# A change to a kernel

A Trainium2 kernel in raw Bass. Each change is traced through the code before it is run; then its result is given, and at the end why.

## The kernel

This version passes the check below. Parts that the changes do not touch are left out, as marked.

~~~python
from contextlib import ExitStack
import concourse.bass as bass
from concourse import mybir
F32 = mybir.dt.float32
F32R = mybir.dt.float32r
U32 = mybir.dt.uint32
I32 = mybir.dt.int32
ALU = mybir.AluOpType
ACT = mybir.ActivationFunctionType
AX = mybir.AxisListType
P = 128
EPS = 1e-5
# ... lines 13 to 18 left out
def graph_attention_and_routed_experts(nc, x, adjT, w_sa, w_saT, w_gcn, a_cols, attn_cols,
                                       attn_bias, gcn_bias, gate_w, routing_bias, w_ffn, hidden, out):
    NTOK, D = out.shape
    NT = x.shape[0] // P
    NPAD = NT * P
    LAST = NTOK - (NT - 1) * P
    KD = D // P
    NE = gate_w.shape[1]
    NEXP = NE + 1
    CHUNKS = hidden_chunks(hidden)
    NC = len(CHUNKS)
    PIECES = [2 * KD * w + D for w in CHUNKS]
    WCOLS = sum(PIECES)
    AT = [sum(PIECES[:j]) for j in range(NC)]
    LOW_DVE = list(range(0, NC, 4))
    LOW_POOL = [j for j in range(NC) if j % 4]
    EVEN, ODD = (NC + 1) // 2, NC // 2
    WIDE = 3
    SHARED = [WIDE] * (NT // WIDE) + ([NT % WIDE] if NT % WIDE else [])
    NSH = len(SHARED)
    BLOCK = WIDE * P
# ... lines 40 to 44 left out
    XS_TILES = MAX_ROUTED + WIDE
    MAXB = NT
    PW = D + 1 + NE
# ... lines 48 to 56 stand in the diff
    sums = nc.dram_tensor("token_sums", [NPAD + P, D], F32, kind="Internal").ap()
    with ExitStack() as ctx:
        def sem(name):
            return ctx.enter_context(nc.semaphore(name))
        def sb(name, shape, dt=F32):
            return ctx.enter_context(nc.sbuf_tensor(name, shape, dt))
        xres = sb("xres", [P, NT, D])
        xn = sb("xn", [P, NT, PW])
        ident = sb("ident", [P, P])
# ... lines 66 to 68 left out
        gatew = sb("gatew", [P, KD, NE])
# ... lines 70 to 102 left out
        stats = sb("stats", [P, NT, 6])
        mv = sb("mv", [P, NT, 2])
        rstd = sb("rstd", [P, NT])
# ... lines 106 to 112 left out
        node = gsb("node", [P, NT, D + 1])
# ... lines 114 to 116 left out
        xT2 = gsb("xT2", [P, 3, KD, P])
# ... lines 118 to 120 left out
        att = gsb("att", [P, NT, 2])
        rows = ExitStack()
        def rsb(name, shape, dt=F32):
            return rows.enter_context(nc.sbuf_tensor(name, shape, dt))
        xnTh = rsb("xnTh", [P, KD, NPAD], F32R)
        xnTl = rsb("xnTl", [P, KD, NPAD], F32R)
# ... lines 127 to 129 left out
        cv = rsb("cv", [P, KD, 6])
        wsT = rsb("wsT", [P, KD, D])
        ac = rsb("ac", [P, KD, 2])
        srep = rsb("srep", [P, 2, P])
        rows.close()
        e_sb = gsb("e_sb", [P, NT, NPAD])
# ... lines 136 to 143 left out
        xg = esb("xg", [P, WIDE, PW])
        xTf = esb("xTf", [P, KD, BLOCK])
        xTh = esb("xTh", [P, KD, BLOCK], F32R)
        xTl = esb("xTl", [P, KD, BLOCK], F32R)
        hid = esb("hid", [P, 2, BLOCK])
        hh = esb("hh", [P, 2, BLOCK], F32R)
        hl = esb("hl", [P, 2, BLOCK], F32R)
        ysb = esb("ysb", [P, WIDE, D])
        meta = esb("meta", [P, WIDE, PW - D])
        dest = esb("dest", [P, WIDE], U32)
        wcol = esb("wcol", [P, WIDE])
        experts.close()
        ps = [ctx.enter_context(nc.psum_tensor(f"bank{i}", [P, 512], F32)) for i in range(8)]
        A_BANK, B_BANK, Y_BANK, X_BANK = (0, 2), (1, 3), (4, 5, 6), 7
        x_in, par_in, adj_in, late_in = sem("x_in"), sem("par_in"), sem("adj_in"), sem("late_in")
        const_set, masks, numbers = sem("const_set"), sem("masks"), sem("numbers")
        dve_step = sem("dve_step")
        var_ready, std_ready = sem("var_ready"), sem("std_ready")
        xn1_ready, xnT_psum, xnTh_ready, xnT_ready = (
            sem("xn1_ready"), sem("xnT_psum"), sem("xnTh_ready"), sem("xnT_ready"))
        u_psum, u_ready, cwh_ready, cw_ready = sem("u_psum"), sem("u_ready"), sem("cwh_ready"), sem("cw_ready")
        node_psum, node_act, node_dve = sem("node_psum"), sem("node_act"), sem("node_dve")
        srep_ready, srow_psum, srow_ready = sem("srep_ready"), sem("srow_psum"), sem("srow_ready")
        score_v, score_w, score_e, e_ready = sem("score_v"), sem("score_w"), sem("score_e"), sem("e_ready")
        xb_psum, xb_ready = sem("xb_psum"), sem("xb_ready")
        att_sum, att_ready = sem("att_sum"), sem("att_ready")
        xa_psum, z_ready, gn_ready = sem("xa_psum"), sem("z_ready"), sem("gn_ready")
        xn2_ready, xT2_psum, xT2_ready = sem("xn2_ready"), sem("xT2_psum"), sem("xT2_ready")
        gate_psum, gate_read, chosen_ready, pos_psum = (
            sem("gate_psum"), sem("gate_read"), sem("chosen_ready"), sem("pos_psum"))
        counts_ready, slots_ready = sem("counts_ready"), sem("slots_ready")
        gshift, gexp_ready = sem("gshift"), sem("gexp_ready")
        adj_free = sem("adj_free")
        rows_filled = sem("rows_filled")
        stage_in = [sem(f"stage_in{i}") for i in range(STAGE)]
        high_dve, high_act, low_dve, low_pool = sem("high_dve"), sem("high_act"), sem("low_dve"), sem("low_pool")
        x_loaded, xT_psum, xTf_ready, xTh_ready, xT_ready = (
            sem("x_loaded"), sem("xT_psum"), sem("xTf_ready"), sem("xTh_ready"), sem("xT_ready"))
        gate_done, up_done, silu_done, h_done = sem("gate_done"), sem("up_done"), sem("silu_done"), sem("h_done")
        hh_ready, hl_ready, down_done = sem("hh_ready"), sem("hl_ready"), sem("down_done")
        meta_read, meta_ready, pos_read = sem("meta_read"), sem("meta_ready"), sem("pos_read")
        y_taken, y_stored, out_stored = sem("y_taken"), sem("y_stored"), sem("out_stored")
# ... lines 186 to 191 stand in the diff
        def low_wait_before(eng, e, j):
            done, mine = (low_pool, LOW_POOL) if j % 4 else (low_dve, LOW_DVE)
            eng.wait_ge(done, (e - 1) * len(mine) + (mine.index(j) + 1))
# ... lines 195 to 199 left out
        def stage_wait(eng, e, j):
            uses = len(range(j % STAGE, NC, STAGE))
            eng.wait_ge(stage_in[j % STAGE], e * (16 * uses) + 16 * (j // STAGE + 1))
        def piece(buf, j):
            return buf[:, AT[j]:AT[j] + PIECES[j]]
        def raw(j):
# ... lines 206 to 211 stand in the diff
        def load_words(eng, name):
            word = [eng.alloc_register(f"{name}_word{i}") for i in range(WORDS)]
            for i, w in enumerate(word):
                eng.reg_load(w, words_i[0:1, i:i + 1])
            regs = (word, *(eng.alloc_register(f"{name}_{what}") for what in ("odd", "more", "more_now")))
            take_digit(eng, regs)
            return regs
        def take_digit(eng, regs):
# ... lines 220 to 224 left out
            for i, w in enumerate(word):
# ... lines 226 to 229 left out
        def go_on(eng, regs):
            _, _, more_next, more_now = regs
# ... lines 232 to 234 left out
            return eng.snap(regs[1], min_val=0, max_val=1) > 0
        def blocks_more(eng, regs):
            return eng.snap(regs[3], min_val=0, max_val=MAXB // 2)
# ... lines 238 to 244 stand in the diff
            sp.dma_start(ac[:, :, :], a_cols.rearrange("(k p) n -> p k n", p=P)).then_inc(par_in, 16)
            sp.dma_start(cv[:, :, 0:4], attn_cols.rearrange("(k p) n -> p k n", p=P)).then_inc(par_in, 16)
            sp.dma_start(gatew[:, :, :], gate_w.rearrange("(k p) n -> p k n", p=P)).then_inc(par_in, 16)
            sp.dma_start(adj_sb[:, :, :], adjT.rearrange("(n p) i -> p n i", p=P)).then_inc(adj_in, 16)
            sp.dma_start(gbias[:, :], gcn_bias.partition_broadcast(P)).then_inc(late_in, 16)
            sp.dma_start(abias[:, :], attn_bias.partition_broadcast(P)).then_inc(late_in, 16)
            sp.dma_start(rbias[:, :], routing_bias.partition_broadcast(P)).then_inc(late_in, 16)
            sp.wait_ge(numbers, 9 + PER_WORD)
            for r, n in FILLS:
                sp.dma_start(xs[r * P:(r + n) * P, :].rearrange("(q p) d -> p q d", p=P),
                             fill[:, :].unsqueeze(1).to_broadcast([P, n, PW])).then_inc(rows_filled, 16)
            sp.dma_start(sums[NPAD:NPAD + P, :], fill[:, 0:D]).then_inc(y_stored, 16)
            sp.wait_ge(rows_filled, 16 * len(FILLS))
            sp.wait_ge(y_stored, 16)
            sp.wait_ge(adj_free, 1)
            def load_expert(e):
                for j in range(NC):
                    if j >= STAGE:
                        low_wait(sp, e, j - STAGE)
                    elif not (isinstance(e, int) and e == 0):
                        low_wait_before(sp, e, before(j, STAGE))
                    src = w_ffn[e, :, AT[j]:AT[j] + PIECES[j]] if isinstance(e, int) else \
                        w_ffn[bass.ds(e, 1), :, AT[j]:AT[j] + PIECES[j]].rearrange("e p n -> (e p) n")
                    sp.dma_start(raw(j), src).then_inc(stage_in[j % STAGE], 16)
# ... lines 269 to 272 left out
            sp.wait_ge(counts_ready, 1)
# ... lines 274 to 276 left out
            sp.wait_ge(rows_moved, all_added)
# ... lines 278 to 280 left out
            sp.wait_ge(out_stored, 16)
        @block.gpsimd
        def _(pool):
            pool.memset(ident[:, :], 0.0).then_inc(const_set, 1)
# ... lines 285 to 299 left out
            pool.tensor_copy(xn[:, :, D], iota_n[:, :]).then_inc(numbers, 1)
# ... lines 301 to 309 left out
            def split_low(e, p, j):
                high_wait(pool, e, j)
                pool.tensor_tensor(piece(WL[p], j), raw(j), piece(WH[p], j).bitcast(F32),
                                   ALU.subtract).then_inc(low_pool, 1)
# ... lines 314 to 317 left out
            for n in range(NT):
                r = LAST if n == NT - 1 else P
                for k in range(TOPK):
                    pool.indirect_dma_start(
                        out=xs[:, :], out_offset=bass.IndirectOffsetOnAxis(ap=slot_i[0:r, k, n:n + 1], axis=0),
                        in_=xn[0:r, n, :], in_offset=None).then_inc(rows_moved, 16)
# ... lines 324 to 329 left out
            def add_rows(size):
                for t in range(size):
# ... lines 332 to 335 left out
                    pool.indirect_dma_start(
                        out=sums[:, :], out_offset=bass.IndirectOffsetOnAxis(ap=dest[:, t:t + 1], axis=0),
# ... lines 338 to 356 left out
                expert(q * 2 + 1, 0)
                expert(q * 2 + 2, 1)
            expert(NEXP - 2, 0)
# ... lines 360 to 373 stand in the diff
                act.wait_ge(srow_psum, cdiv(c + w, P))
                act.activation(srow[:, c:c + w], ps[b][:, 0:w], ACT.Copy).then_inc(srow_ready, 1)
            for n in range(NT):
                act.wait_ge(node_psum, n + 1)
                act.activation(node[:, n, 0:D], ps[3 + n % 2][:, 0:D], ACT.Copy)
                act.activation(node_adj[:, n, 0:D], ps[3 + n % 2][:, D:2 * D], ACT.Copy).then_inc(node_act, 1)
# ... lines 380 to 382 left out
            act.wait_ge(srow_ready, 3)
            act.wait_ge(node_dve, NT)
            def score(n):
                act.activation(e_sb[:, n, :], srow[:, :], ACT.Identity, bias=scol[:, n, 3:4]).then_inc(score_v, 1)
            score(0)
            for n in range(NT):
# ... lines 389 to 391 left out
                act.activation(e_sb[:, n, :], e_sb[:, n, :], ACT.Exp, scale=-1.0).then_inc(score_e, 1)
                act.wait_ge(xb_psum, n + 1)
                act.activation(xb[:, n, :], ps[3 + n % 2][:, 0:D + 2], ACT.Copy).then_inc(xb_ready, 1)
# ... lines 395 to 415 stand in the diff
                    act.activation(xTf[:, :, 0:2 * P], ps[X_BANK][:, :].rearrange("p (k t) -> p k t", k=KD),
                                   ACT.Copy).then_inc(xTf_ready, 1)
                else:
                    act.activation(xTf[:, :, 2 * P:BLOCK], ps[X_BANK][:, 0:KD * P].rearrange("p (k t) -> p k t", k=KD),
# ... lines 420 to 425 stand in the diff
                act.dma_start(sums[first_row:first_row + size * P, :].rearrange("(q p) d -> p q d", p=P),
                              ysb[:, 0:size, :]).then_inc(y_stored, 16)
            def compute(g, t, size, prep, first=False, rows_next=True, regs=None):
                if rows_next:
# ... lines 430 to 432 left out
                    load_rows(t + size)
                n = size * P
                def high(c):
                    act.wait_ge(h_done, g * NC + (c + 1))
                    if c >= 2:
                        act.wait_ge(down_done, g * NC + (c - 1))
                    elif not first:
                        act.wait_ge(down_done, g * NC)
                    r = CHUNKS[c]
                    act.activation(hh[0:r, c % 2, 0:n], hid[0:r, c % 2, 0:n], ACT.Copy).then_inc(hh_ready, 1)
                for c in range(NC):
                    if c == 2 and isinstance(g, int) and g:
                        store_own(g - 1)
                    act.wait_ge(gate_done, g * NC + (c + 1))
                    if c >= 2:
                        act.wait_ge(hl_ready, g * NC + (c - 1))
                    elif not first:
                        act.wait_ge(hl_ready, g * NC)
                    r = CHUNKS[c]
                    act.activation(hid[0:r, c % 2, 0:n], ps[A_BANK[c % 2]][0:r, 0:n], ACT.Silu).then_inc(silu_done, 1)
# ... lines 453 to 456 left out
                    for j in pieces_at(c, prep):
                        if j % 2:
                            split_high(prep[0], prep[1], j)
                    take_x = TAKE_X_FIRST if first else TAKE_X
                    if first and c == 4:
                        act.wait_ge(gshift, 1)
                        act.activation(top[:, :, 0:TOPK], top[:, :, 0:TOPK], ACT.Exp).then_inc(gexp_ready, 1)
                    if c == take_x[0]:
                        act.wait_ge(xT_ready, g * KD + KD)
                        take_xT(g + 1, 0)
                    if c == take_x[1]:
                        take_xT(g + 1, 1)
                act.wait_ge(up_done, g * NC + NC)
                act.wait_ge(xTf_ready, g * 2 + 4)
                high_xT(0)
# ... lines 472 to 482 stand in the diff
                compute(g, NT - size, size, (1, 1) if g == NSH - 2 else None, first=g == 0,
                        rows_next=g == NSH - 1)
            store_own(NSH - 1)
# ... lines 486 to 513 left out
        def _(dve):
            steps = [0]
            def link(ins):
# ... lines 517 to 545 stand in the diff
                dve.tensor_copy(scol[:, n, :], ps[5 + n % 2][:, 2:6]).then_inc(node_dve, 1)
                dve.wait_ge(node_dve, n + 1)
                if n >= 2:
                    dve.wait_ge(srow_psum, n - 1)
                dve.tensor_copy(srep[:, n % 2, :], scol[:, n, 2:3].to_broadcast([P, P])).then_inc(srep_ready, 1)
            dve.wait_ge(adj_in, 16)
            def mask(n):
                dve.wait_ge(score_e, n + 1)
                dve.scalar_tensor_tensor(out=e_sb[:, n, :], in0=adj_sb[:, n, :], scalar=0.0, in1=e_sb[:, n, :],
                                         op0=ALU.not_equal, op1=ALU.mult).then_inc(e_ready, 1)
            for n in range(NT):
                dve.wait_ge(score_v, n + 1)
                dve.scalar_tensor_tensor(out=e_sb[:, n, :], in0=e_sb[:, n, :], scalar=0.01, in1=e_sb[:, n, :],
                                         op0=ALU.mult, op1=ALU.max).then_inc(score_w, 1)
# ... lines 560 to 564 left out
            dve.wait_ge(late_in, 48)
            link(dve.tensor_tensor(att[:, :, :], xb[:, :, D:D + 2], scol[:, :, 0:2], ALU.add))
            dve.tensor_tensor(att[:, :, :], att[:, :, :], abias[:, :].unsqueeze(1).to_broadcast([P, NT, 2]),
                              ALU.add).then_inc(att_sum, 1)
            link(dve.tensor_tensor(xb[:, :, 0:D], xb[:, :, 0:D], gbias[:, :].unsqueeze(1).to_broadcast([P, NT, D]),
                                   ALU.add))
            dve.wait_ge(att_ready, 1)
            link(dve.tensor_tensor(xb[:, :, 0:D], xb[:, :, 0:D], att[:, :, 1:2].to_broadcast([P, NT, D]), ALU.mult))
            def mix(n):
                pa = ps[n % 3]
                dve.wait_ge(xa_psum, n + 1)
                link(dve.tensor_scalar(small[:, n, 0:1], pa[:, D:D + 1], ATTN_EPS, None, ALU.add))
                link(dve.reciprocal(small[:, n, 1:2], small[:, n, 0:1]))
                link(dve.tensor_tensor(small[:, n, 2:3], small[:, n, 1:2], att[:, n, 0:1], ALU.mult))
                dve.scalar_tensor_tensor(out=z[:, n % 2, :], in0=pa[:, 0:D], scalar=small[:, n, 2:3],
                                         in1=xb[:, n, 0:D], op0=ALU.mult, op1=ALU.add).then_inc(z_ready, 1)
            def add_graph(n):
                dve.wait_ge(gn_ready, n + 1)
                link(dve.tensor_tensor(xres[:, n, :], xres[:, n, :], z[:, n % 2, :], ALU.add))
                link(dve.bn_stats(stats[:, n, :], xres[:, n, :]))
                link(dve.bn_aggr(mv[:, n, :], stats[:, n, :]))
                last = dve.tensor_scalar(rstd[:, n:n + 1], mv[:, n, 1:2], EPS, None, ALU.add)
                if n in GROUP_ENDS:
                    last.then_inc(var_ready, 1)
            def norm(n):
                firsts = [a for a, _ in GROUPS]
                if n in firsts:
                    q = firsts.index(n)
                    dve.wait_ge(std_ready, 2 + q)
                    part = slice(*GROUPS[q])
                    link(dve.reciprocal(rstd[:, part], rstd[:, part]))
# ... lines 596 to 620 stand in the diff
                    dve.tensor_copy(piece(WH[p], j), raw(j)).then_inc(high_dve, 1)
                if j % 4 == 0:
# ... lines 623 to 632 stand in the diff
                for t in ROUTE.get(i - 1, ()):
# ... lines 634 to 645 stand in the diff
                for n in LATE:
                    route(n)
                dve.wait_ge(numbers, 9 + PER_WORD)
                dve.wait_ge(masks, 3)
                link(dve.tensor_copy(top_f[:, :, :], top_i[:, :, 0:TOPK]))
                for k in range(TOPK):
                    last = dve.tensor_tensor(onehot[:, k, :, :], number_e[:, :].unsqueeze(1).to_broadcast([P, NT, NE]),
                                             top_f[:, :, k:k + 1].to_broadcast([P, NT, NE]), ALU.is_equal)
                link(last)
                link(dve.tensor_scalar(onehot[:, :, NT - 1, :], onehot[:, :, NT - 1, :], valid[:, 0:1], None, ALU.mult))
                link(dve.tensor_tensor(pick[:, 0:2, :, :], onehot[:, 0:2, :, :], onehot[:, 2:4, :, :], ALU.add))
                dve.tensor_tensor(chosen[:, :, :], pick[:, 0, :, :], pick[:, 1, :, :], ALU.add).then_inc(chosen_ready, 1)
                dve.tensor_tensor(top_f[:, :, :], top[:, :, 0:TOPK], top[:, :, 0:1].to_broadcast([P, NT, TOPK]),
                                  ALU.subtract).then_inc(gate_read, 1)
                dve.wait_ge(gate_read, NT + 1)
                dve.tensor_copy(top[:, :, 0:TOPK], top_f[:, :, :]).then_inc(gshift, 1)
            def count_tiles():
                dve.wait_ge(pos_psum, 1)
                each = ps[X_BANK][:, NT * NE:2 * NT * NE].rearrange("p (n e) -> p n e", n=NT)
                for n in range(NT):
                    link(dve.tensor_tensor(base[:, n + 1, :], base[:, n, :], each[:, n, :], ALU.add))
                earlier = ps[X_BANK][:, 0:NT * NE].rearrange("p (n e) -> p n e", n=NT)
                dve.tensor_tensor(slot[:, :, :], earlier, base[:, 0:NT, :], ALU.add).then_inc(pos_read, 1)
                dve.wait_ge(pos_read, 1)
            def count_blocks():
# ... lines 671 to 682 left out
                link(dve.scalar_tensor_tensor(out=digits, in0=extra[:, :], scalar=2.0, in1=odd[:, :],
                                              op0=ALU.mult, op1=ALU.add))
                link(dve.tensor_tensor(digit[:, :, :], digit[:, :, :], place[:, :, :], ALU.mult))
# ... lines 686 to 688 left out
            def find_slots():
                link(dve.tensor_tensor(slot0[:, :], tiles_to[:, :], ntile[:, :], ALU.subtract))
                link(dve.tensor_scalar(slot0[:, :], slot0[:, :], float(P), None, ALU.mult))
                link(dve.tensor_tensor(slot[:, :, :], slot[:, :, :], slot0[:, :].unsqueeze(1).to_broadcast([P, NT, NE]),
                                       ALU.add))
                link(dve.tensor_tensor(pick[:, :, :, :], onehot[:, :, :, :],
                                       slot[:, :, :].unsqueeze(1).to_broadcast([P, TOPK, NT, NE]), ALU.mult))
                link(dve.tensor_reduce(slot_k[:, :, :], pick[:, :, :, :], AX.X, ALU.add))
                link(dve.tensor_copy(slot_i[:, :, :], slot_k[:, :, :]))
            def weigh():
                dve.wait_ge(gexp_ready, 1)
                link(dve.tensor_reduce(gsum[:, :], top[:, :, 0:TOPK], AX.X, ALU.add))
                link(dve.reciprocal(gsum[:, :], gsum[:, :]))
                link(dve.tensor_tensor(top_f[:, :, :], top[:, :, 0:TOPK],
                                       gsum[:, :].unsqueeze(2).to_broadcast([P, NT, TOPK]), ALU.mult))
                for k in range(TOPK):
                    last = dve.tensor_tensor(pick[:, k, :, :], onehot[:, k, :, :],
                                             top_f[:, :, k:k + 1].to_broadcast([P, NT, NE]), ALU.mult)
                link(last)
# ... lines 708 to 717 stand in the diff
                    dve.tensor_copy(meta[:, :, :], xg[:, :, D:PW]).then_inc(meta_read, 1)
                def low(c):
                    r = CHUNKS[c]
                    dve.wait_ge(hh_ready, g * NC + (c + 1))
                    dve.tensor_tensor(hl[0:r, c % 2, 0:n], hid[0:r, c % 2, 0:n], hh[0:r, c % 2, 0:n].bitcast(F32),
                                      ALU.subtract).then_inc(hl_ready, 1)
                for c in range(NC):
                    r = CHUNKS[c]
                    dve.wait_ge(up_done, g * NC + (c + 1))
                    dve.wait_ge(silu_done, g * NC + (c + 1))
                    dve.tensor_tensor(hid[0:r, c % 2, 0:n], hid[0:r, c % 2, 0:n], ps[B_BANK[c % 2]][0:r, 0:n], ALU.mult)\
# ... lines 729 to 733 left out
                    for j in pieces_at(c, prep):
                        split(prep[0], prep[1], j)
                    if isinstance(g, int) and g == 0 and c in ROUTING:
                        ROUTING[c]()
                    if e is not None and c == 4:
# ... lines 739 to 741 left out
                        dve.tensor_copy(wcol[:, :], meta[:, :, bass.ds(e, 1)].rearrange("p q a -> p (q a)"))\
                            .then_inc(meta_ready, 1)
                low_xT(g + 1, 0)
                low(NC - 1)
                for k in range(1, KD):
                    low_xT(g + 1, k)
                dve.wait_ge(down_done, g * NC + NC)
                if e is None:
                    dve.wait_ge(y_stored, g * 16 + 16)
                    for q in range(size):
                        dve.tensor_tensor(ysb[:, q, :], ps[Y_BANK[q]][:, 0:D], xres[:, t + q, :], ALU.add)\
                            .then_inc(y_taken, 1)
                else:
                    dve.wait_ge(meta_ready, g + (1 - NSH))
# ... lines 756 to 763 stand in the diff
            dve.reg_mov(block_no, NSH)
            dve.reg_mov(tile_no, NT)
            def routed(size, e, prep, regs=None):
# ... lines 767 to 785 left out
                expert(q * 2 + 2, (q * 2 + 3, 1))
            expert(NEXP - 2, (NEXP - 1, 0))
            expert(NEXP - 1, None)
# ... lines 789 to 806 stand in the diff
                pe.wait_ge(xnT_ready, n + 1)
                if n >= 2:
                    pe.wait_ge(node_act, n - 1)
                    pe.wait_ge(node_dve, n - 1)
                for k in range(KD):
                    for m, (a, w) in enumerate(((xnTh, cwh), (xnTl, cwh), (xnTh, cwl))):
                        pe.matmul(ps[3 + n % 2][:, :], a[:, k, cols], w[:, k, :],
                                  start=(k == 0 and m == 0), stop=(k == KD - 1 and m == 2))
                for k in range(KD):
                    for m, a in enumerate((xnTh, xnTl)):
                        last = pe.matmul(ps[5 + n % 2][:, 0:6], a[:, k, cols].bitcast(F32), cv[:, k, :],
                                         start=(k == 0 and m == 0), stop=(k == KD - 1 and m == 1))
                last.then_inc(node_psum, 1)
            def left_row(n):
                pe.wait_ge(srep_ready, n + 1)
                pe.matmul(ps[n // 4][:, n % 4 * P:(n % 4 + 1) * P], srep[:, n % 2, :], ident[:, :],
# ... lines 823 to 828 stand in the diff
                node_row(n)
                if n:
                    left_row(n - 1)
            left_row(NT - 1)
            pe.wait_ge(adj_in, 16)
            pe.wait_ge(node_act, NT)
            pe.wait_ge(node_dve, NT)
            for i in range(NT):
                if i >= 2:
                    pe.wait_ge(xb_ready, i - 1)
                for n in range(NT):
# ... lines 840 to 874 stand in the diff
                    for k in range(KD):
                        o = (k * len(tiles) + q % 2) * P if half == 0 else k * P
                        last = pe.transpose(ps[X_BANK][:, o:o + P], rows(q)[:, k * P:(k + 1) * P], ident[:, :])
                last.then_inc(xT_psum, 1)
            def own_rows(g):
                first = sum(SHARED[:g])
                return lambda q: xn[:, min(first + q, NT - 1), :]
            def scattered_rows(q):
                return xg[:, q, :]
            def up(p, g, c, n):
                r, at = CHUNKS[c], AT[c]
                for m, (bank, done) in enumerate(((A_BANK, gate_done), (B_BANK, up_done))):
                    terms = [(w, x, k) for w, x in ((WH, xTh), (WL, xTh), (WH, xTl)) for k in range(KD)]
                    for s, (w, x, k) in enumerate(terms):
                        if c == 0 and m == 0 and s == 2 * KD:
                            pe.wait_ge(xT_ready, g * KD + KD)
                        o = at + (m * KD + k) * r
                        last = pe.matmul(ps[bank[c % 2]][0:r, 0:n], w[p][:, o:o + r], x[:, k, 0:n],
                                         start=(s == 0), stop=(s == len(terms) - 1))
                    last.then_inc(done, 1)
            def down(p, g, c, size):
                r, o = CHUNKS[c], AT[c] + 2 * KD * CHUNKS[c]
                pe.wait_ge(hh_ready, g * NC + (c + 1))
                for q in range(size):
                    for s, w in enumerate((WL, WH)):
                        pe.matmul(ps[Y_BANK[q]][:, 0:D], hh[0:r, c % 2, q * P:(q + 1) * P], w[p][0:r, o:o + D],
                                  start=(c == 0 and s == 0), stop=False)
                pe.wait_ge(hl_ready, g * NC + (c + 1))
                for q in range(size):
# ... lines 904 to 925 stand in the diff
                pe.wait_ge(gate_read, NT)
                picked = chosen[:, :, :].rearrange("p n e -> p (n e)")
# ... lines 928 to 934 stand in the diff
                pe.wait_ge(xTh_ready, g * KD + KD)
                for c in range(NC + LAG):
# ... lines 937 to 942 stand in the diff
                    if first and c in ROUTING:
                        ROUTING[c]()
                    if c == 3 and regs is not None:
                        go_on(pe, regs)
                    if c == LAG and first:
                        pe.wait_ge(gate_read, LATE[0])
# ... lines 949 to 952 left out
                    if c == take_x[0]:
                        if loaded:
                            pe.wait_ge(x_loaded, g * 16 + 16 * (2 - NSH))
                        elif g == 0:
                            pe.wait_ge(pos_read, 1)
                        transpose_x(0, next_rows)
                    if c == take_x[1]:
# ... lines 960 to 965 stand in the diff
            for g, size in enumerate(SHARED):
                last_own = g == NSH - 1
# ... lines 968 to 995 left out
def _layout(inputs):
# ... lines 997 to 1008 left out
    ne, _, h = w1.shape
# ... lines 1010 to 1049 left out
~~~

## The check

Each version is built for the chip and then run in the instruction-level simulator with its race detector on. The run must end, and the outputs must be finite and agree with the reference within bounds. A version can fail by a data race, a semaphore race, a deadlock, NaN or inf, wrong values, a read of memory that it has not written, or a refusal by the build. The simulator fills memory that was never written with NaN and refuses most reads of bytes that still belong to an earlier tile.

## Change 1, to the kernel above

~~~diff
--- before.py
+++ after.py
@@ -48,9 +48,8 @@
     STAGE = 4
     GROUPS = [(0, 6), (6, 9), (9, NT)]
     GROUP_ENDS = [b - 1 for _, b in GROUPS]
-    ROUTE = {7: (0, 1), 8: (2, 3), 9: (4, 5), 10: (6, 7, 8)}
-    STEPS = max(ROUTE) + 3
-    LATE = tuple(range(*GROUPS[-1]))
+    ROUTE = {7: (0, 1), 8: (2, 3), 9: (4, 5)}
+    MID, LATE = (tuple(range(*g)) for g in GROUPS[1:])
     def before(j, ring):
         return max(c for c in range(NC) if c % ring == j % ring)
     xs = nc.dram_tensor("expert_inputs", [XS_TILES * P, PW], F32, kind="Internal").ap()
@@ -186,6 +185,19 @@
         rows_moved = sem("rows_moved")
         SCATTERS = NT * TOPK
         FILLS = [(r, min(4, XS_TILES - r)) for r in range(0, XS_TILES, 4)]
+        def norm_bank(t):
+            if t in LATE:
+                return X_BANK, (t - LATE[0]) * KD * P, NT
+            if t in MID:
+                q = t - MID[0] + 1
+                return 3 + q // 2, q % 2 * KD * P, LATE[0]
+            return 3 + t % 2, 0, t + 1
+        def gate_bank(t):
+            if t in LATE:
+                return X_BANK, (t - LATE[0]) * NE, NT
+            if t in MID:
+                return 5, (t - MID[0]) * NE, LATE[0]
+            return 5 + t % 2, 0, t + 1
         def low_wait(eng, e, j):
             done, mine = (low_pool, LOW_POOL) if j % 4 else (low_dve, LOW_DVE)
             eng.wait_ge(done, e * len(mine) + (mine.index(j) + 1))
@@ -206,6 +218,7 @@
             return stage[j % STAGE][:, 0:PIECES[j]]
         SPLIT_AT = {0: (0, 1), **{c: (c + 1,) for c in range(1, NC - 4)}, NC - 4: (NC - 3, NC - 2), NC - 3: (NC - 1,)}
         TAKE_X = (5, 7)
+        X_PARTS = [(0, NT // 2), (NT // 2, NT)]
         TAKE_X_FIRST = (7, 9)
         def pieces_at(c, prep):
             return () if prep is None else SPLIT_AT.get(c, ())
@@ -238,7 +251,8 @@
         block = ctx.enter_context(nc.Block())
         @block.sync
         def _(sp):
-            sp.dma_start(xres[:, :, :], x.rearrange("(n p) d -> p n d", p=P)).then_inc(x_in, 16)
+            for a, b in X_PARTS:
+                sp.dma_start(xres[:, a:b, :], x[a * P:b * P, :].rearrange("(n p) d -> p n d", p=P)).then_inc(x_in, 16)
             sp.dma_start(cw[:, :, 0:D], w_sa.rearrange("(k p) n -> p k n", p=P)).then_inc(par_in, 16)
             sp.dma_start(cw[:, :, D:2 * D], w_gcn.rearrange("(k p) n -> p k n", p=P)).then_inc(par_in, 16)
             sp.dma_start(wsT[:, :, :], w_saT.rearrange("(k p) n -> p k n", p=P)).then_inc(par_in, 16)
@@ -360,14 +374,14 @@
             expert(NEXP - 1, None)
         @block.scalar
         def _(act):
+            act.wait_ge(var_ready, 1)
+            act.activation(rstd[:, :], rstd[:, :], ACT.Sqrt).then_inc(std_ready, 1)
             act.wait_ge(par_in, 16 * 6)
             act.activation(cwh[:, :, :], cw[:, :, :], ACT.Copy).then_inc(cwh_ready, 1)
-            act.wait_ge(var_ready, 1)
-            act.activation(rstd[:, :], rstd[:, :], ACT.Sqrt).then_inc(std_ready, 1)
             for n in range(NT):
                 act.wait_ge(xnT_psum, n + 1)
                 act.activation(xnTh[:, :, n * P:(n + 1) * P],
-                               ps[n % 2][:, 0:KD * P].rearrange("p (k t) -> p k t", k=KD),
+                               ps[n % 4][:, 0:KD * P].rearrange("p (k t) -> p k t", k=KD),
                                ACT.Copy).then_inc(xnTh_ready, 1)
             def take_srow(b):
                 c, w = b * 512, min(512, NPAD - b * 512)
@@ -395,21 +409,6 @@
             def split_high(e, p, j):
                 stage_wait(act, e, j)
                 act.activation(piece(WH[p], j), raw(j), ACT.Copy).then_inc(high_act, 1)
-            act.wait_ge(att_sum, 1)
-            act.activation(att[:, :, :], att[:, :, :], ACT.Sigmoid).then_inc(att_ready, 1)
-            for n in range(NT):
-                act.wait_ge(z_ready, n + 1)
-                act.activation(z[:, n % 2, :], z[:, n % 2, :], ACT.Sigmoid).then_inc(gn_ready, 1)
-                if n % 2:
-                    split_high(0, 0, n)
-                if n in GROUP_ENDS:
-                    q = GROUP_ENDS.index(n)
-                    part = slice(*GROUPS[q])
-                    act.wait_ge(var_ready, 2 + q)
-                    act.activation(rstd[:, part], rstd[:, part], ACT.Sqrt).then_inc(std_ready, 1)
-            def load_rows(t):
-                act.dma_start(xg[:, :, :], xs[bass.ds((t - NT) * P, BLOCK), :].rearrange("(q p) d -> p q d", p=P))\
-                    .then_inc(x_loaded, 16)
             def take_xT(g, half):
                 act.wait_ge(xT_psum, g * 2 + (half + 1))
                 if half == 0:
@@ -420,6 +419,27 @@
                                    ACT.Copy).then_inc(xTf_ready, 1)
             def high_xT(k):
                 act.activation(xTh[:, k, :], xTf[:, k, :], ACT.Copy).then_inc(xTh_ready, 1)
+            act.wait_ge(att_sum, 1)
+            act.activation(att[:, :, :], att[:, :, :], ACT.Sigmoid).then_inc(att_ready, 1)
+            for n in range(NT):
+                act.wait_ge(z_ready, n + 1)
+                act.activation(z[:, n % 2, :], z[:, n % 2, :], ACT.Sigmoid).then_inc(gn_ready, 1)
+                if n % 2:
+                    split_high(0, 0, n)
+                if n == NT - 1:
+                    take_xT(0, 0)
+                    take_xT(0, 1)
+                    act.wait_ge(xTf_ready, 2)
+                    for k in range(KD):
+                        high_xT(k)
+                if n in GROUP_ENDS:
+                    q = GROUP_ENDS.index(n)
+                    part = slice(*GROUPS[q])
+                    act.wait_ge(var_ready, 2 + q)
+                    act.activation(rstd[:, part], rstd[:, part], ACT.Sqrt).then_inc(std_ready, 1)
+            def load_rows(t):
+                act.dma_start(xg[:, :, :], xs[bass.ds((t - NT) * P, BLOCK), :].rearrange("(q p) d -> p q d", p=P))\
+                    .then_inc(x_loaded, 16)
             def store_own(g):
                 act.wait_ge(y_taken, sum(SHARED[:g + 1]))
                 first_row, size = sum(SHARED[:g]) * P, SHARED[g]
@@ -472,11 +492,6 @@
                 high(NC - 1)
                 for k in range(1, KD):
                     high_xT(k)
-            take_xT(0, 0)
-            take_xT(0, 1)
-            act.wait_ge(xTf_ready, 2)
-            for k in range(KD):
-                high_xT(k)
             for g, size in enumerate(SHARED):
                 if g == NSH - 1:
                     act.wait_ge(rows_moved, 16 * SCATTERS)
@@ -517,29 +532,30 @@
                 steps[0] += 1
                 ins.then_inc(dve_step, 1)
                 dve.wait_ge(dve_step, steps[0])
-            dve.wait_ge(x_in, 16)
-            for n in range(NT):
-                last = dve.bn_stats(stats[:, n, :], xres[:, n, :])
+            for i, (a, b) in enumerate(X_PARTS):
+                dve.wait_ge(x_in, 16 * (i + 1))
+                for n in range(a, b):
+                    last = dve.bn_stats(stats[:, n, :], xres[:, n, :])
             link(last)
             for n in range(NT):
                 last = dve.bn_aggr(mv[:, n, :], stats[:, n, :])
             link(last)
             dve.tensor_scalar(rstd[:, :], mv[:, :, 1], EPS, None, ALU.add).then_inc(var_ready, 1)
+            dve.wait_ge(std_ready, 1)
+            link(dve.reciprocal(rstd[:, :], rstd[:, :]))
+            for n in range(NT):
+                dve.tensor_scalar(xn[:, n, 0:D], xres[:, n, :], mv[:, n, 0:1], rstd[:, n:n + 1],
+                                  ALU.subtract, ALU.mult).then_inc(xn1_ready, 1)
             dve.wait_ge(cwh_ready, 1)
             dve.tensor_tensor(cwl[:, :, :], cw[:, :, :], cwh[:, :, :].bitcast(F32), ALU.subtract).then_inc(cw_ready, 1)
-            dve.wait_ge(std_ready, 1)
-            link(dve.reciprocal(rstd[:, :], rstd[:, :]))
-            for n in range(NT):
-                dve.tensor_scalar(xn[:, n, 0:D], xres[:, n, :], mv[:, n, 0:1], rstd[:, n:n + 1],
-                                  ALU.subtract, ALU.mult).then_inc(xn1_ready, 1)
             dve.memset(node[:, :, D:D + 1], 1.0)
-            dve.wait_ge(u_psum, 1)
-            dve.tensor_copy(cv[:, :, 4:6], ps[2][:, 0:2 * KD].rearrange("p (k c) -> p k c", k=KD)).then_inc(u_ready, 1)
             for n in range(NT):
                 dve.wait_ge(xnTh_ready, n + 1)
                 cols = slice(n * P, (n + 1) * P)
-                dve.tensor_tensor(xnTl[:, :, cols], ps[n % 2][:, 0:KD * P].rearrange("p (k t) -> p k t", k=KD),
+                dve.tensor_tensor(xnTl[:, :, cols], ps[n % 4][:, 0:KD * P].rearrange("p (k t) -> p k t", k=KD),
                                   xnTh[:, :, cols].bitcast(F32), ALU.subtract).then_inc(xnT_ready, 1)
+            dve.wait_ge(u_psum, 1)
+            dve.tensor_copy(cv[:, :, 4:6], ps[7][:, 0:2 * KD].rearrange("p (k c) -> p k c", k=KD)).then_inc(u_ready, 1)
             for n in range(NT):
                 dve.wait_ge(node_psum, n + 1)
                 dve.tensor_copy(node_adj[:, n, D:D + 2], ps[5 + n % 2][:, 0:2])
@@ -596,25 +612,21 @@
                 dve.tensor_scalar(xn[:, n, 0:D], xres[:, n, :], mv[:, n, 0:1], rstd[:, n:n + 1],
                                   ALU.subtract, ALU.mult).then_inc(xn2_ready, 1)
             def take_xT2(n):
-                if n in LATE:
-                    bank, o = X_BANK, (n - LATE[0]) * KD * P
-                    dve.wait_ge(xT2_psum, NT)
-                else:
-                    bank, o = 3 + n % 2, 0
-                    dve.wait_ge(xT2_psum, n + 1)
+                bank, o, count = norm_bank(n)
+                dve.wait_ge(xT2_psum, count)
                 dve.tensor_copy(xT2[:, n % 3, :, :], ps[bank][:, o:o + KD * P].rearrange("p (k t) -> p k t", k=KD))\
                     .then_inc(xT2_ready, 1)
             def route(n):
-                if n in LATE:
-                    bank, o = X_BANK, (n - LATE[0]) * NE
-                    dve.wait_ge(gate_psum, NT)
-                else:
-                    bank, o = 5 + n % 2, 0
-                    dve.wait_ge(gate_psum, n + 1)
+                bank, o, count = gate_bank(n)
+                dve.wait_ge(gate_psum, count)
                 dve.tensor_tensor(gates[:, n, :], ps[bank][:, o:o + NE], rbias[:, :], ALU.add).then_inc(gate_read, 1)
                 dve.wait_ge(gate_read, n + 1)
                 link(dve.max(top[:, n, :], gates[:, n, :]))
                 link(dve.max_index(top_i[:, n, :], top[:, n, :], gates[:, n, :]))
+            def low_xT(g, k):
+                dve.wait_ge(xTh_ready, g * KD + (k + 1))
+                dve.tensor_tensor(xTl[:, k, :], xTf[:, k, :], xTh[:, k, :].bitcast(F32), ALU.subtract)\
+                    .then_inc(xT_ready, 1)
             def split(e, p, j):
                 if j % 2 == 0:
                     stage_wait(dve, e, j)
@@ -623,10 +635,9 @@
                     high_wait(dve, e, j)
                     dve.tensor_tensor(piece(WL[p], j), raw(j), piece(WH[p], j).bitcast(F32), ALU.subtract)\
                         .then_inc(low_dve, 1)
-            for i in range(STEPS):
-                if i < NT:
-                    mix(i)
-                if 1 <= i <= NT:
+            for i in range(NT - 1):
+                mix(i)
+                if i:
                     add_graph(i - 1)
                 for t in ROUTE.get(i, ()):
                     norm(t)
@@ -634,12 +645,31 @@
                     take_xT2(t)
                 for t in ROUTE.get(i - 2, ()):
                     route(t)
-                if 2 <= i < 2 + NC:
-                    split(0, 0, i - 2)
+                if i:
+                    split(0, 0, i - 1)
+            mix(NT - 1)
+            add_graph(NT - 2)
+            for j in range(NT - 2, NC):
+                split(0, 0, j)
+            add_graph(NT - 1)
+            for t in ROUTE[NT - 2]:
+                take_xT2(t)
+            for t in ROUTE[NT - 3]:
+                route(t)
+            for k in range(KD):
+                low_xT(0, k)
+            for t in MID:
+                norm(t)
+            for t in ROUTE[NT - 2]:
+                route(t)
+            for t in MID:
+                take_xT2(t)
             def norm_late():
                 for n in LATE:
                     norm(n)
             def take_late():
+                for n in MID:
+                    route(n)
                 for n in LATE:
                     take_xT2(n)
             def choose():
@@ -708,10 +738,6 @@
                 link(dve.tensor_tensor(pick[:, 0:2, :, :], pick[:, 0:2, :, :], pick[:, 2:4, :, :], ALU.add))
                 dve.tensor_tensor(xn[:, :, D + 1:PW], pick[:, 0, :, :], pick[:, 1, :, :], ALU.add).then_inc(slots_ready, 1)
             ROUTING = {0: norm_late, 1: take_late, 2: choose, 4: count_tiles, 5: count_blocks, 6: find_slots, 7: weigh}
-            def low_xT(g, k):
-                dve.wait_ge(xTh_ready, g * KD + (k + 1))
-                dve.tensor_tensor(xTl[:, k, :], xTf[:, k, :], xTh[:, k, :].bitcast(F32), ALU.subtract)\
-                    .then_inc(xT_ready, 1)
             def compute(g, t, size, e, prep, regs=None):
                 n = size * P
                 if e is not None:
@@ -756,8 +782,6 @@
                     for q in range(size):
                         dve.tensor_scalar(ysb[:, q, :], ps[Y_BANK[q]][:, 0:D], wcol[:, q:q + 1], None, ALU.mult)\
                             .then_inc(y_taken, 1)
-            for k in range(KD):
-                low_xT(0, k)
             for g, size in enumerate(SHARED):
                 compute(g, sum(SHARED[:g]), size, None, (1, 1) if g == NSH - 2 else None)
             block_no, tile_no = dve.alloc_register("dve_block"), dve.alloc_register("dve_tile")
@@ -789,18 +813,19 @@
         @block.tensor
         def _(pe):
             pe.wait_ge(masks, 1)
-            pe.wait_ge(par_in, 16 * 6)
-            for c in range(KD):
-                for k in range(KD):
-                    last = pe.matmul(ps[2][:, 2 * c:2 * c + 2], wsT[:, k, c * P:(c + 1) * P], ac[:, k, :],
-                                     start=(k == 0), stop=(k == KD - 1))
-            last.then_inc(u_psum, 1)
+            def w_columns():
+                pe.wait_ge(par_in, 16 * 6)
+                for c in range(KD):
+                    for k in range(KD):
+                        last = pe.matmul(ps[7][:, 2 * c:2 * c + 2], wsT[:, k, c * P:(c + 1) * P], ac[:, k, :],
+                                         start=(k == 0), stop=(k == KD - 1))
+                last.then_inc(u_psum, 1)
             def transpose_xn(n):
                 pe.wait_ge(xn1_ready, n + 1)
-                if n >= 2:
-                    pe.wait_ge(xnT_ready, n - 1)
+                if n >= 4:
+                    pe.wait_ge(xnT_ready, n - 3)
                 for k in range(KD):
-                    last = pe.transpose(ps[n % 2][:, k * P:(k + 1) * P], xn[:, n, k * P:(k + 1) * P], ident[:, :])
+                    last = pe.transpose(ps[n % 4][:, k * P:(k + 1) * P], xn[:, n, k * P:(k + 1) * P], ident[:, :])
                 last.then_inc(xnT_psum, 1)
             def node_row(n):
                 cols = slice(n * P, (n + 1) * P)
@@ -823,6 +848,8 @@
                           start=True, stop=True).then_inc(srow_psum, 1)
             for n in range(NT):
                 transpose_xn(n)
+                if n == 3:
+                    w_columns()
             pe.wait_ge(u_ready, 1)
             pe.wait_ge(cw_ready, 1)
             for n in range(NT):
@@ -840,35 +867,40 @@
                     last = pe.matmul(ps[3 + i % 2][:, 0:D + 2], adj_sb[:, n, i * P:(i + 1) * P], node_adj[:, n, :],
                                      start=(n == 0), stop=(n == NT - 1))
                 last.then_inc(xb_psum, 1)
-            for i in range(STEPS):
-                if i < NT:
+            def gate(t):
+                pe.wait_ge(xT2_ready, t + 1)
+                if t in ROUTE[NT - 2] or t not in MID + LATE and t >= 2:
+                    pe.wait_ge(gate_read, t - 1)
+                bank, o, _ = gate_bank(t)
+                for k in range(KD):
+                    last = pe.matmul(ps[bank][:, o:o + NE], xT2[:, t % 3, k, :], gatew[:, k, :],
+                                     start=(k == 0), stop=(k == KD - 1))
+                last.then_inc(gate_psum, 1)
+            def transpose_norm(t):
+                pe.wait_ge(xn2_ready, t + 1)
+                if t < MID[0] and t >= 2:
+                    pe.wait_ge(xT2_ready, t - 1)
+                bank, o, _ = norm_bank(t)
+                for k in range(KD):
+                    last = pe.transpose(ps[bank][:, o + k * P:o + (k + 1) * P], xn[:, t, k * P:(k + 1) * P], ident[:, :])
+                last.then_inc(xT2_psum, 1)
+            for i in range(NT):
+                if i == 0:
+                    pe.wait_ge(srow_ready, 3)
+                if i >= 3:
+                    pe.wait_ge(z_ready, i - 2)
+                for n in range(NT):
                     if i == 0:
-                        pe.wait_ge(srow_ready, 3)
-                    if i >= 3:
-                        pe.wait_ge(z_ready, i - 2)
-                    for n in range(NT):
-                        if i == 0:
-                            pe.wait_ge(e_ready, n + 1)
-                        last = pe.matmul(ps[i % 3][:, 0:D + 1], e_sb[:, n, i * P:(i + 1) * P], node[:, n, 0:D + 1],
-                                         start=(n == 0), stop=(n == NT - 1))
-                    last.then_inc(xa_psum, 1)
+                        pe.wait_ge(e_ready, n + 1)
+                    last = pe.matmul(ps[i % 3][:, 0:D + 1], e_sb[:, n, i * P:(i + 1) * P], node[:, n, :],
+                                     start=(n == 0), stop=(n == NT - 1))
+                last.then_inc(xa_psum, 1)
                 for t in ROUTE.get(i - 2, ()):
-                    pe.wait_ge(xT2_ready, t + 1)
-                    if t >= 2:
-                        pe.wait_ge(gate_read, t - 1)
-                    for k in range(KD):
-                        last = pe.matmul(ps[5 + t % 2][:, 0:NE], xT2[:, t % 3, k, :], gatew[:, k, :],
-                                         start=(k == 0), stop=(k == KD - 1))
-                    last.then_inc(gate_psum, 1)
+                    gate(t)
                 for t in ROUTE.get(i - 1, ()):
-                    pe.wait_ge(xn2_ready, t + 1)
-                    if t >= 2:
-                        pe.wait_ge(xT2_ready, t - 1)
                     if t == 0:
                         pe.wait_ge(xb_ready, NT)
-                    for k in range(KD):
-                        last = pe.transpose(ps[3 + t % 2][:, k * P:(k + 1) * P], xn[:, t, k * P:(k + 1) * P], ident[:, :])
-                    last.then_inc(xT2_psum, 1)
+                    transpose_norm(t)
             def transpose_x(half, rows):
                 tiles = (0, 1) if half == 0 else (2,)
                 for q in tiles:
@@ -904,22 +936,21 @@
                     last = pe.matmul(ps[Y_BANK[q]][:, 0:D], hl[0:r, c % 2, q * P:(q + 1) * P], WH[p][0:r, o:o + D],
                                      start=False, stop=(c == NC - 1))
                 last.then_inc(down_done, 1)
-            def transpose_late():
-                pe.wait_ge(xn2_ready, NT)
+            def transpose_mid():
+                pe.wait_ge(xT2_ready, MID[0])
+                for t in MID:
+                    transpose_norm(t)
+            def middle():
+                pe.wait_ge(gate_read, MID[0])
+                for t in MID:
+                    gate(t)
                 pe.wait_ge(xTf_ready, 2)
                 for t in LATE:
-                    for k in range(KD):
-                        o = ((t - LATE[0]) * KD + k) * P
-                        last = pe.transpose(ps[X_BANK][:, o:o + P], xn[:, t, k * P:(k + 1) * P], ident[:, :])
-                    last.then_inc(xT2_psum, 1)
+                    transpose_norm(t)
             def gate_late():
                 pe.wait_ge(xT2_ready, NT)
                 for t in LATE:
-                    o = (t - LATE[0]) * NE
-                    for k in range(KD):
-                        last = pe.matmul(ps[X_BANK][:, o:o + NE], xT2[:, t % 3, k, :], gatew[:, k, :],
-                                         start=(k == 0), stop=(k == KD - 1))
-                    last.then_inc(gate_psum, 1)
+                    gate(t)
             def positions():
                 pe.wait_ge(masks, 3)
                 pe.wait_ge(chosen_ready, 1)
@@ -928,7 +959,7 @@
                 pe.matmul(ps[X_BANK][:, 0:NT * NE], tri[:, :], picked, start=True, stop=True)
                 pe.matmul(ps[X_BANK][:, NT * NE:2 * NT * NE], ones[:, :], picked, start=True, stop=True)\
                     .then_inc(pos_psum, 1)
-            ROUTING = {1: transpose_late, 2: gate_late, 3: positions}
+            ROUTING = {0: transpose_mid, 1: middle, 2: gate_late, 3: positions}
             def compute(g, t, size, p, e, next_rows, loaded, regs=None):
                 first = isinstance(g, int) and g == 0
                 take_x = TAKE_X_FIRST if first else TAKE_X
@@ -937,6 +968,8 @@
                     if c < NC:
                         if e is not None:
                             low_wait(pe, e, c)
+                        if c == 1 and first:
+                            pe.wait_ge(xT2_ready, LATE[0])
                         if c >= 2:
                             pe.wait_ge(h_done, g * NC + (c - 1))
                         up(p, g, c, size * P)
@@ -960,6 +993,8 @@
                         pe.wait_ge(xTf_ready, g * 2 + 3)
                         transpose_x(1, next_rows)
             transpose_x(0, own_rows(0))
+            for t in ROUTE[NT - 2]:
+                gate(t)
             pe.wait_ge(xTf_ready, 1)
             transpose_x(1, own_rows(0))
             pe.wait_ge(z_ready, NT)
~~~

### Trace

1. The diff, hunk by hunk.
- Constants: `ROUTE` loses step 10, `STEPS` goes, `MID` and `LATE` come from `GROUPS[1:]`.
- `norm_bank`, `gate_bank`: banks 3 to 7, with counts for `xT2_psum` and `gate_psum`.
- `X_PARTS`; SP loads `xres` with two DMAs, both on `x_in`.
- ACT: `Sqrt` ahead of `cwh`; `ps[n % 4]`; `take_xT(0, ...)` and `high_xT` move into trip `NT - 1` (`xTf`, `xTh`, bank 7).
- DVE: the `x_in` wait is split; `xn` comes before `cwl`; the `cv` copy reads `ps[7]` after the `xnTl` loop; `take_xT2` and `route` use the helpers; the mix loop is unrolled at its end; `low_xT` moves up; MID routes move into `take_late`.
- PE: `w_columns` in bank 7 at n == 3; four-bank transposes; `gate`, `transpose_norm`, `transpose_mid`, `middle`; a wait `xT2_ready >= LATE[0]` before `up` of c = 1.

2. Sizes. `take_xT` views a whole 512-word bank as KD by 2P, so KD = 2 and D = 256. `ROUTE[NT - 2]` must be a key, the loop through i = 9 contains every step, and three `srow` banks cover NPAD. This fits NT = 11: MID = (6, 7, 8), LATE = (9, 10), SHARED = [3, 3, 3, 2], NSH = 4. The old loop ran i to 12 with `split(0, 0, i - 2)`, so NC is at most 11.

3. The `xres` load. SP issues, back to back with no wait between, `xres[:, 0:5, :]` and `xres[:, 5:11, :]`, each `.then_inc(x_in, 16)`. DVE runs `dve.wait_ge(x_in, 16 * (i + 1))`: trip 0 waits for 16 and reads tiles 0 to 4, trip 1 waits for 32 and reads tiles 5 to 10. Does 16 mean that the first DMA landed? The two write different bytes, but both count on one semaphore and both can be in flight. The Trainium skill's page on DMA says that a DMA's 16 is the sum of increments from engines that finish independently, that completion is not FIFO per issuing engine, and that with two DMAs in flight on one semaphore a wait for the first one's total can be filled by increments of the second. Here increments of the tiles 5 to 10 load can help make 16 while part of tiles 0 to 4 is missing. Then `bn_stats(stats[:, n, :], xres[:, n, :])` for n = 0 to 4 reads bytes still being written. Sharing the SP queue gives no completion order, and nothing printed delays the second issue. The wait can be met by different increments.

4. Do the other multi-DMA semaphores do this? `par_in` is waited at `16 * 6` and `late_in` at 48, their full totals. `rows_filled` is waited at `16 * len(FILLS)`, also full. `stage_in` has one semaphore per slot, and the next use of a slot waits for `low_wait`. So `x_in >= 16` is a new kind of wait here, on a partial total while a second DMA can be in flight on the same semaphore. The final `x_in >= 32` is a full total, but it comes after the first reads.

5. First normalisation. ACT waits `var_ready` 1, takes `Sqrt`, then waits `par_in` for `cwh`. DVE waits `std_ready` 1, writes `xn`, then waits `cwh_ready`. PE transposes 0 to 3 use banks 0 to 3. Transpose 4 waits `xnT_ready` 1, and transpose 10 waits 7, so each bank is read by ACT and DVE before reuse. `w_columns` waits only on `par_in` and writes bank 7. DVE copies it after all 11 `xnTl`, and PE waits `u_ready` before `node_row(0)` writes bank 3. No cycle and no bank overlap here.

6. Mix loop and routing. PE i = 8 transposes 0, 1. At i = 9 it gates 0, 1 and transposes 2, 3. At i = 10 it gates 2, 3 and transposes 4, 5. DVE i = 7 norms 0, 1; i = 8 norms 2, 3 and takes 0, 1; i = 9 norms 4, 5, takes 2, 3 and routes 0, 1. `mix(10)` needs `xa_psum` 11, posted before PE's gates of i = 10. `z[:, 0]` is rewritten by `mix(10)` after `add_graph(8)`, which is linked. `xT2` slot 2 for tile 5 held tile 2, whose gate precedes transpose 5 on PE, and the take waits `xT2_psum` 6. This closes.

7. Does the tail deadlock? ACT at n = 10 posts `gn_ready` 11 before waiting `xT_psum` 1 and 2. DVE `add_graph(10)` needs only that sigmoid. It then takes 4, 5 and routes 2, 3 without ACT. PE gates 4, 5 with `gate_read` 3 and 4, then `xTf_ready` 1, then the second half. ACT casts, DVE runs `low_xT`, then norms 6 to 8 on `std_ready` 3, which ACT posted at n = 8. `split(0, 0, 10)` waits for a piece whose slot is freed by piece 6, split at i = 7. No cycle.

8. MID tiles. `norm_bank` gives tile 6 bank 3 at 256, tile 7 bank 4 at 0, tile 8 bank 4 at 256. `transpose_mid` waits `xT2_ready` 6, so tiles 4 and 5 have left banks 3 and 4. DVE reads only at `xT2_psum` 9, when PE has finished all three. PE then waits `xT2_ready` 9 before `up` of c = 1 writes banks 2 and 3. MID gates use bank 5 after `gate_read` 6, read at `gate_psum` 9. The wait `gate_read, LATE[0]` at c == LAG protects Y banks 4 to 6. LATE transposes wait `xTf_ready` 2 and `xn2_ready` 10, 11, which `norm_late` posts at c = 0. This closes.

9. Does the earlier write of `xTf`, `xTh`, `xTl` hit a buffer of the graph stage? `xT_psum` 1 follows all mix matmuls on PE, which complete in order, so `e_sb` and `node` reads are over. `xT2` was already live beside `xTf` in the old LATE takes. `z[:, 0]` is still read by `add_graph(10)`, while ACT no longer waits `var_ready` 4 first. The lines that place `z` and the start of the experts region are left out, so no finding is taken.

10. Forecast. The routing changes close by their waits. The fault is `x_in >= 16` with two DMAs outstanding on one semaphore, at the first DVE instruction. The detector should call it ambiguous on the semaphore, whatever the data does in that run; the unordered `xres` read follows from it. A semaphore race is expected first.

Verdict before the run: it fails with a semaphore race (chance of passing: 12 in 100).

### Result

The version failed with a semaphore race.

~~~text
SemaphoreRace: DVE (I-3572) waits for semaphore $100 x_in >= 16, which can be met by SP (I-52) (incremented it to 16) and also by SP (I-53) (incremented it to 32): on hardware the wait may pass after either.
~~~

## Trying a fix

Step 3 found this fault. The message's SP (I-52) and SP (I-53) are the two `xres` loads on `x_in`, and DVE (I-3572) is the trip 0 wait for 16. Each outstanding load needs its own semaphore, counted to its full 16; step 4 shows the other printed waits sound.

~~~diff
--- before.py
+++ after.py
@@ -220,4 +220,5 @@
         TAKE_X = (5, 7)
         X_PARTS = [(0, NT // 2), (NT // 2, NT)]
+        X_SEMS = (x_in, sem("x_rest"))
         TAKE_X_FIRST = (7, 9)
         def pieces_at(c, prep):
@@ -252,6 +253,6 @@
         @block.sync
         def _(sp):
-            for a, b in X_PARTS:
-                sp.dma_start(xres[:, a:b, :], x[a * P:b * P, :].rearrange("(n p) d -> p n d", p=P)).then_inc(x_in, 16)
+            for (a, b), landed in zip(X_PARTS, X_SEMS):
+                sp.dma_start(xres[:, a:b, :], x[a * P:b * P, :].rearrange("(n p) d -> p n d", p=P)).then_inc(landed, 16)
             sp.dma_start(cw[:, :, 0:D], w_sa.rearrange("(k p) n -> p k n", p=P)).then_inc(par_in, 16)
             sp.dma_start(cw[:, :, D:2 * D], w_gcn.rearrange("(k p) n -> p k n", p=P)).then_inc(par_in, 16)
@@ -534,5 +535,5 @@
                 dve.wait_ge(dve_step, steps[0])
             for i, (a, b) in enumerate(X_PARTS):
-                dve.wait_ge(x_in, 16 * (i + 1))
+                dve.wait_ge(X_SEMS[i], 16)
                 for n in range(a, b):
                     last = dve.bn_stats(stats[:, n, :], xres[:, n, :])
~~~

Each wait now counts one load alone, so neither load can fill the other's 16, and both still go out without a wait between them. One more semaphore is taken, and a left-out use of `x_in` would now cover only the first part. The larger risk is a hidden fault: `xTf` is written while `add_graph(NT - 1)` may still read `z`, and their placement is left out. The routing waits close, so a pass is likely. Chance of passing: 82 in 100.

The patched version passed the check.

The pass confirms that one semaphore per load removes the reported race; the patched version was not run on a chip. It cures the fault, adds no order between the loads, and gives up only one more semaphore. "step 4 shows the other printed waits sound" is too wide: step 4 checks `par_in`, `late_in`, `rows_filled` and `stage_in`. "Each outstanding load needs its own semaphore" is too strict: one wait for `x_in >= 32` before any read of `xres` would also be sound, but it would hold back the first tiles until both loads had landed. The feared `z` overlap, a guess at left-out placement, raised no report; the routing hunks were not tested alone.

## Why change 1 failed

A wait for 16 proves that a DMA has landed only when no other DMA in flight can help make that 16. The rule comes from the message and from the Trainium skill's DMA page. Before the change, one DMA loaded all of `xres`, so the wait for 16 was its full total. A run on a chip can go wrong too: the page reports stale partitions on trn2 in one program with this pattern. This kernel on a chip is not run.

The trace in hindsight. Step 3 decided it, and step 4 rightly separates it from `par_in` and `late_in`, waited at full totals.

NT = 11 and KD = 2 in step 2 were inferred from printed lines, the input shapes being left out. Step 9 stayed open on left-out lines; the patched version, with those hunks unchanged, shows no such fault in the simulator.

To carry over. When one DMA is split into several that are in flight together on one semaphore, check each wait on a partial total: it does not show that a particular part has landed, while the full total, or a semaphore per DMA, does.
